# A change to a kernel

A Trainium2 kernel in raw Bass. Each change is traced through the code before it is run; then its result is given, and at the end why.

## The inputs

From the reference program:

~~~python
kernel_name = 'mk_cond_seq_d2_seqx_r8_2ebdb4'
~~~

The reference program's inputs, by name, type and shape:

~~~text
x: float32 [8, 128, 144]
cond_1152: float32 [8, 144]
L0_cond_W_qkv: float32 [144, 432]
L0_cond_b_qkv: float32 [432]
L0_cond_W_proj: float32 [144, 144]
L0_cond_b_proj: float32 [144]
L0_cond_W_fc1: float32 [144, 576]
L0_cond_b_fc1: float32 [576]
L0_cond_W_fc2: float32 [576, 144]
L0_cond_b_fc2: float32 [144]
L0_cond_W_ada: float32 [144, 864]
L0_cond_b_ada: float32 [864]
L1_cond_qkv_w: float32 [144, 432]
L1_cond_qkv_b: float32 [432]
L1_cond_out_w: float32 [144, 144]
L1_cond_out_b: float32 [144]
L1_cond_w1: float32 [144, 576]
L1_cond_b1: float32 [576]
L1_cond_w2: float32 [576, 144]
L1_cond_b2: float32 [144]
L1_cond_ada_w: float32 [144, 864]
L1_cond_ada_b: float32 [864]
~~~

## The kernel

This version passes the check below. Parts that the changes do not touch are left out, as marked.

~~~python
import concourse.bass as bass
from concourse import mybir
from contextlib import ExitStack
def dit_two_blocks(nc, x, cond_t, w_ada, w_qkv, w_proj, w_fc1, w_fc2, marks, out):
    F32 = mybir.dt.float32
    F32R = mybir.dt.float32r
    ALU = mybir.AluOpType
    ACT = mybir.ActivationFunctionType
    AX = mybir.AxisListType
    B, T, C = x.shape
    L = w_qkv.shape[0]
    P = 128
    H = 16
    D = C // H
    R = C - P
    F = w_fc1.shape[2]
    MT = -(-F // P)
    FR = F - (MT - 1) * P
    HP = P // 4
# ... lines 20 to 22 left out
    BANK = 512
# ... lines 24 to 27 left out
    ADA = 6 * C
    AC = ADA // 4
    LO_R, HI_R, ONES, LO_A = C, C + R, C + 2 * R, 2 * P
    MAX_HI, MAX_LO = 3 * D, 3 * D + 1
    ctx = ExitStack()
    with ctx:
        def sb(name, shape, dt=F32):
            return ctx.enter_context(nc.sbuf_tensor(name, shape, dt))
        def sem(name):
            return ctx.enter_context(nc.semaphore(name))
        X = sb("X", [P, B, C])
        MOD1 = sb("MOD1", [P, B, 3 * C])
        MOD2 = sb("MOD2", [P, B, 3 * C])
        consts = sb("consts", [P, P + 1])
        ident, low_row = consts[:, 0:P], consts[:, P:P + 1]
        ident_r = sb("ident_r", [P, P], F32R)
        cT = sb("cT", [P, 2, B])
        ce = sb("ce", [P, 2, B])
        cr = sb("cr", [P, 2, B])
        cs = sb("cs", [P, 2, HP])
        wada = sb("wada", [P, L, 2, ADA])
        ada = sb("ada", [P, L, AC])
        raw_q = sb("raw_q", [P, 2, 3 * C])
        wq = sb("wq", [P, 3, 3 * C], F32R)
        raw_1 = sb("raw_1", [P, 2, MT * P])
        w1 = sb("w1", [P, 3, MT * P], F32R)
        split_hi = sb("split_hi", [P, MT * P], F32R)
        split_lo = sb("split_lo", [P, MT * P])
        w2 = sb("w2", [P, MT, C])
        wp = sb("wp", [P, 2, C])
        bst = sb("bst", [P, 2, 6])
        mv = sb("mv", [P, 2, 2])
        veps = sb("veps", [P, 2])
# ... lines 61 to 66 stand in the diff
        h1m = sb("h1m", [P, 2, C])
        hf = sb("hf", [P, 2, C])
        HS = sb("HS", [P, 2, 3 * P], F32R)
        HT = sb("HT", [P, 3, T], F32R)
        HTM = sb("HTM", [P, NG, 3, GB * T], F32R)
        QK = sb("QK", [P, 3, 2, H * HP], F32R)
        V = sb("V", [P, 4, H * HP])
# ... lines 74 to 79 left out
        warm = sb("warm", [P, BANK], F32R)
# ... lines 81 to 85 left out
        GE = sb("GE", [P, NG, MT, GB * T])
        S1 = ctx.enter_context(nc.psum_tensor("S1", [P, 2 * BANK], F32))
        S2 = ctx.enter_context(nc.psum_tensor("S2", [P, 2 * BANK], F32))
# ... lines 89 to 96 stand in the diff
        wada_rest_in = [sem(f"wada{i}_rest_in") for i in range(L)]
        raw_q_in = sem("raw_q_in")
# ... lines 99 to 106 stand in the diff
        ada_out = [sem(f"ada{i}_out") for i in range(L)]
        dve_step = sem("dve_step")
        pool_step = sem("pool_step")
        cleared = sem("cleared")
        warm_ready = sem("warm_ready")
        wp_cleared = sem("wp_cleared")
        pool_cleared = sem("pool_cleared")
        dve_cleared = sem("dve_cleared")
# ... lines 115 to 118 left out
        ada_ready = sem("ada_ready")
        masked = sem("masked")
        wq_hi = sem("wq_hi")
        wq_ready = sem("wq_ready")
        w1_hi = sem("w1_hi")
        w1_ready = sem("w1_ready")
        stats_done = sem("stats_done")
        scaled = sem("scaled")
        rstd_done = sem("rstd_done")
        h_ready = sem("h_ready")
        hs_hi = sem("hs_hi")
        hs_lo = sem("hs_lo")
        t1_done = sem("t1_done")
        ht_evac = sem("ht_evac")
        qkv_done = sem("qkv_done")
# ... lines 134 to 160 left out
        def fc2_bank(l, b):
            return b7 if l == L - 1 and b % 2 else b4
        def s1_bank(b, half):
            return S2 if b == 0 and half == 1 else S1
        def heads(ap):
            return ap.rearrange("p (h r) -> p h r", r=HP)
        def by_row(ap):
            return ap.rearrange("p (g j r) -> p j g r", r=HP, g=G)
        FIRST, LAST = -3, B + 1
        def norms(i):
            if i < B - 4:
                return [i + 3]
# ... lines 173 to 178 stand in the diff
        @block.sync
        def _(sp):
            def load(to, frm, s):
                sp.dma_start(to, frm).then_inc(s, 16)
            def load_split(raw, w, l, n, s):
                load(raw[:, 0, 0:n], w[l, 0:P, :], s)
                load(raw[0:w.shape[1] - P, 1, 0:n], w[l, P:, :], s)
            def load_ada(l, half):
                cols = slice(half * 3 * C, (half + 1) * 3 * C)
                load(wada[:, l, 0, cols], w_ada[l, 0:P, cols], wada_in[2 * l + half])
            def store_ada(l):
                sp.wait_ge(ada_ready, l + 1)
                load(ada_dram[l, :, :].rearrange("b (g c) -> g b c", g=4), ada[:, l, :], ada_out[l])
            def load_mods(mod, l, b0, b1, half, s):
                load(mod[:, b0:b1, :],
                     ada_dram[l, b0:b1, half * 3 * C:(half + 1) * 3 * C].partition_broadcast(P), s)
# ... lines 195 to 200 stand in the diff
                    sp.wait_ge(proj_done, B * l)
                else:
                    sp.wait_ge(wp_cleared, 1)
                load(wp[:, 0, :], w_proj[l, 0:P, :], wp_in)
                load(wp[0:R + 1, 1, :], w_proj[l, P:C + 1, :], wp_in)
            def load_fc1(l):
                if l > 0:
                    sp.wait_ge(w1_ready, l)
                load_split(raw_1, w_fc1, l, F, raw_1_in)
            def load_fc2(l):
                if l > 0:
                    sp.wait_ge(fc2_done, B * l)
                load(w2[:, 0:MT - 1, :], w_fc2[l, 0:(MT - 1) * P, :].rearrange("(m p) c -> p m c", p=P), w2_in)
                load(w2[0:FR + 1, MT - 1, :], w_fc2[l, (MT - 1) * P:F + 1, :], w2_in)
            def load_mod1(l):
                sp.wait_ge(ada_out[l], 16)
# ... lines 217 to 224 stand in the diff
            def load_mod2(l, pair):
                if l > 0 and pair == 0:
# ... lines 227 to 245 stand in the diff
            load_fc1(0)
            load_proj(0)
            for l in range(L):
                for b in range(B):
                    sp.wait_ge(kt_evac, B * l + b + 1)
# ... lines 251 to 261 left out
            for b in range(B):
                sp.wait_ge(x2_done, B * (L - 1) + b + 1)
                load(out[b, :, :], X[:, b, :], out_done)
            sp.wait_ge(out_done, 16 * B)
        @block.gpsimd
        def _(pool):
            steps, masks = [0], [0]
            def link(ins):
                steps[0] += 1
                ins.then_inc(pool_step, 1)
                pool.wait_ge(pool_step, steps[0])
            def low_weights(l, part, raw, w, n, hi, ready):
                pieces = [slice(c, min(c + P, n)) for c in range(0, n, P)]
                if part == 0:
                    pool.wait_ge(hi, 2 * l + 1)
                    for c in pieces:
                        last = nc.gpsimd.tensor_scalar(split_lo[:, c], split_hi[:, c].bitcast(F32), low_row, 1.0,
                                                       ALU.mult, ALU.mult)
                    last.then_inc(masked, 1)
                elif part == 1:
                    masks[0] += 1
                    pool.wait_ge(masked, masks[0])
                    for c in pieces:
                        nc.gpsimd.tensor_tensor(w[:, 2, c], raw[:, 1, c], split_lo[:, c], ALU.subtract)
                else:
                    pool.wait_ge(hi, 2 * l + 2)
# ... lines 288 to 293 stand in the diff
                nc.gpsimd.tensor_tensor(rstd[:, q % 2:q % 2 + 1], veps[:, q % 2:q % 2 + 1], mhalf[:],
                                        ALU.pow).then_inc(rstd_done, 1)
            def modulate(q, l, b):
                k = slice(q % 2, q % 2 + 1)
# ... lines 298 to 307 stand in the diff
                hs, h = HS[:, q % 2, :], hf[:, q % 2, :]
                pool.wait_ge(hs_hi, q + 1)
                nc.gpsimd.tensor_tensor(hs[:, LO_A:LO_A + P], h[:, 0:P], hs[:, 0:P].bitcast(F32), ALU.subtract)
                nc.gpsimd.tensor_tensor(hs[:, LO_R:LO_R + R], h[:, P:C], hs[:, P:C].bitcast(F32), ALU.subtract)
                nc.gpsimd.tensor_copy(hs[:, HI_R:HI_R + R], hs[:, P:C].bitcast(F32)).then_inc(hs_lo, 1)
            def add_residual(n, b):
                pool.wait_ge(mul_done, n + 1)
                nc.gpsimd.tensor_tensor(X[:, b, :], X[:, b, :], tmp[:, n % 2, :], ALU.add).then_inc(x1_done, 1)
            def slot(l, i):
                q0, n = 2 * B * l, B * l + i
                for q in norms(i):
                    inv_std(q0 + q)
                for q in norms(i):
                    if q < B:
                        modulate(q0 + q, l, q)
                if 2 <= i < 5:
                    low_weights(l, i - 2, raw_1, w1, MT * P, w1_hi, w1_ready)
                if 6 <= i < 9 and l + 1 < L:
                    low_weights(l + 1, i - 6, raw_q, wq, 3 * C, wq_hi, wq_ready)
                for q in norms(i):
# ... lines 328 to 344 stand in the diff
                    for i in range(FIRST, 0):
                        slot(l + 1, i)
# ... lines 347 to 354 stand in the diff
            def high_part(q):
                act.wait_ge(h_ready, q + 1)
                if q >= 2:
                    act.wait_ge(t1_done, q - 1)
                nc.scalar.copy(HS[:, q % 2, 0:C], hf[:, q % 2, :]).then_inc(hs_hi, 1)
            def evac_ht(q, n):
                act.wait_ge(t1_done, q + 1)
                if n > 0:
                    act.wait_ge(qkv_done, n)
                nc.scalar.copy(HT[:].rearrange("p k t -> p (k t)"), b5[:, 0:3 * T]).then_inc(ht_evac, 1)
            def split_qkv(n):
                act.wait_ge(qkv_done, n + 1)
                if n >= 3:
                    act.wait_ge(t3_done, n - 2)
                if n >= 4:
                    act.wait_ge(pv_done[1], n - 3)
                for k, slot in ((0, 0), (1, D)):
                    src = b5[:, k * C:(k + 1) * C].rearrange("p (h d) -> p h d", d=D)
                    dst = heads(QK[:, n % 3, k, :])[:, :, slot:slot + 2 * D].rearrange("p h (s d) -> p h s d", d=D)
                    nc.scalar.copy(dst, src.unsqueeze(2).broadcast_to([P, H, 2, D]))
                nc.scalar.copy(heads(V[:, n % 4, :])[:, :, 0:D],
                               b5[:, 2 * C:3 * C].rearrange("p (h d) -> p h d", d=D)).then_inc(split_done, 1)
            def evac_q1(n):
                act.wait_ge(tq_done, n + 1)
                if n >= 2:
                    act.wait_ge(s1_done[1], n - 1)
                nc.scalar.copy(Q1T[:, n % 2, :], b7[:]).then_inc(q1_evac, 1)
            def evac_q2(n):
# ... lines 383 to 385 left out
                nc.scalar.copy(Q2T[:], b6[:]).then_inc(q2_evac, 1)
# ... lines 387 to 392 left out
            def evac_ot(n):
# ... lines 394 to 396 left out
                nc.scalar.copy(OT[:], b7[:, 0:2 * T]).then_inc(ot_evac, 1)
            def evac_o(n):
# ... lines 399 to 401 left out
                nc.scalar.copy(oT[:].rearrange("p k t -> p (k t)"), b4[:, 0:2 * T]).then_inc(o_evac, 1)
            def evac_htm(q, n):
# ... lines 404 to 407 left out
                nc.scalar.copy(HTM[:, g, :, c:c + T],
                               b5[:, 0:3 * T].rearrange("p (k t) -> p k t", k=3)).then_inc(ht_evac, 1)
            def gelu(gg, g, m):
# ... lines 411 to 413 left out
                rows = P if m < MT - 1 else FR
                nc.scalar.activation(GE[0:rows, g, m, :], fc1_bank[(MT * g + m) % 4][0:rows, :],
                                     ACT.Gelu_apprx_tanh).then_inc(gelu_done, 1)
            def finish_ada(l):
                act.wait_ge(ada_mm, l + 1)
                nc.scalar.copy(ada[:, l, :], ada_bank[l][:, 0:AC]).then_inc(ada_ready, 1)
            def slot(l, i):
                q0, n0 = 2 * B * l, B * l
                for q in transposes(i)[0:1]:
                    if q < B:
                        evac_ht(q0 + q, n0 + q)
                    else:
# ... lines 426 to 434 stand in the diff
                    high_weights(i - 1, l, raw_1, w1, MT * P, raw_1_in, w1_hi)
                if i in (6, 7) and l + 1 < L:
                    if i == 6:
                        act.wait_ge(qkv_done, n0 + B)
                    high_weights(i - 6, l + 1, raw_q, wq, 3 * C, raw_q_in, wq_hi)
                if 0 <= i - 1 < B:
                    exp_half(n0 + i - 1, 0)
                if 0 <= i + 2 < B:
                    split_qkv(n0 + i + 2)
                if l + 1 < L and i == B - 1:
                    finish_ada(l + 1)
                if 0 <= i - 2 < B:
# ... lines 447 to 453 stand in the diff
                if 0 <= i < B:
                    evac_q2(n0 + i)
                if 0 <= i - 1 < B:
                    evac_ot(n0 + i - 1)
                for q in split_norms(i)[1]:
                    high_part(q0 + q)
                for q in transposes(i)[1:]:
                    evac_htm(q0 + q, n0 + q - B)
# ... lines 462 to 480 stand in the diff
                q0, n0 = 2 * B * l + B, B * l
                gelu(NG * l, 0, 3)
                high_part(q0 + B - 1)
# ... lines 484 to 486 left out
                for m in range(MT):
                    gelu(NG * l + 1, 1, m)
                    if l + 1 < L and m - 3 in range(FIRST, 0):
                        slot(l + 1, m - 3)
        @block.vector
        def _(dve):
            steps = [0]
            def link(ins):
                steps[0] += 1
                ins.then_inc(dve_step, 1)
                dve.wait_ge(dve_step, steps[0])
            def norm_stats(q, b):
                if q >= 2:
                    dve.wait_ge(h_ready, q - 1)
                link(nc.vector.bn_stats(bst[:, q % 2, :], X[:, b, :]))
                nc.vector.bn_aggr(mv[:, q % 2, :], bst[:, q % 2, :]).then_inc(stats_done, 1)
            def scale_mlp(q, l, b):
                dve.wait_ge(stats_done, q + 1)
                dve.wait_ge(mod2_in[b // 2], 16 * (l + 1))
                nc.vector.scalar_tensor_tensor(out=h1m[:, q % 2, :], in0=X[:, b, :], scalar=mv[:, q % 2, 0:1],
                                               in1=MOD2[:, b, C:2 * C],
                                               op0=ALU.subtract, op1=ALU.mult).then_inc(scaled, 1)
            def shift_mlp(q, l, b):
                dve.wait_ge(scaled, B * l + b + 1)
                dve.wait_ge(rstd_done, q + 1)
                dve.wait_ge(h_ready, q)
                dve.wait_ge(hs_lo, q - 1)
# ... lines 514 to 528 stand in the diff
                dve.wait_ge(hs_hi, q + 1)
                dve.wait_ge(hs_lo, q)
                nc.vector.tensor_tensor(hs[:, LO_A:LO_A + P], h[:, 0:P], hs[:, 0:P].bitcast(F32), ALU.subtract)
                nc.vector.tensor_tensor(hs[:, LO_R:LO_R + R], h[:, P:C], hs[:, P:C].bitcast(F32), ALU.subtract)
                nc.vector.tensor_copy(hs[:, HI_R:HI_R + R], hs[:, P:C].bitcast(F32)).then_inc(hs_lo, 1)
# ... lines 534 to 544 stand in the diff
                    v = heads(QK[:, n % 3, k, :])
                    last = nc.vector.tensor_tensor(v[:, :, slot:slot + D],
                                                   b5[:, k * C:(k + 1) * C].rearrange("p (h d) -> p h d", d=D),
                                                   v[:, :, D:2 * D].bitcast(F32), ALU.subtract)
                last.then_inc(lo_done, 1)
            def evac_kt(n):
                dve.wait_ge(tk_done, n + 1)
                if n >= 3:
                    dve.wait_ge(s2_done[1], n - 2)
                nc.vector.tensor_copy(KT[:, n % 3, :], b6[:]).then_inc(kt_evac, 1)
            def neg_max(b, n, half):
                dve.wait_ge(s1_done[half], n + 1)
                if n >= 2:
                    dve.wait_ge(nm_done, n - 1)
                nc.vector.tensor_reduce(nm[:, n % 2, half * H // 2:(half + 1) * H // 2],
                                        s1_bank(b, half)[:].rearrange("p (h t) -> p h t", t=T), AX.X, ALU.max,
                                        negate=True).then_inc(max_done[half], 1)
            def split_max(n):
                v = by_row(QK[:, n % 3, 0, :])
                m = nm[:, n % 2, :].rearrange("p (j g) -> p j g", g=G).unsqueeze(3)
                dve.wait_ge(max_done[1], n + 1)
                link(nc.vector.tensor_copy(v[:, :, :, MAX_HI:MAX_HI + 1], m))
                nc.vector.tensor_tensor(v[:, :, :, MAX_LO:MAX_LO + 1], m, v[:, :, :, MAX_HI:MAX_HI + 1].bitcast(F32),
                                        ALU.subtract).then_inc(nm_done, 1)
            def normalise(n):
                v = b4[:, 0:2 * T].rearrange("p (a r) -> p a r", r=HP)[:, :, 0:2 * ODD].rearrange(
# ... lines 571 to 573 left out
                link(nc.vector.reciprocal(r, v[:, :, :, D:D + 1]))
                if n > 0:
                    dve.wait_ge(t5_done, n)
                nc.vector.tensor_tensor(o[:, 0:C].rearrange("p (a k d) -> p a k d", d=D, k=2), v[:, :, :, 0:D],
                                        r.broadcast_to([P, H // 2, 2, D]), ALU.mult).then_inc(norm_done, 1)
            def gate(n, b):
# ... lines 580 to 582 left out
                nc.vector.tensor_tensor(tmp[:, n % 2, :], b4[:, 2 * T:2 * T + C], MOD1[:, b, 2 * C:3 * C],
                                        ALU.mult).then_inc(mul_done, 1)
            def residual2(l, b):
                n = B * l + b
                dve.wait_ge(fc2_done, n + 1)
                nc.vector.tensor_tensor(tmp2[:, n % 2, :], fc2_bank(l, b)[:, 0:C], MOD2[:, b, 2 * C:3 * C],
                                        ALU.mult).then_inc(mul2_done, 1)
                dve.wait_ge(mul2_done, n + 1)
                nc.vector.tensor_tensor(X[:, b, :], X[:, b, :], tmp2[:, n % 2, :], ALU.add).then_inc(x2_done, 1)
            def stats(l, q):
                n = B * l
# ... lines 594 to 600 stand in the diff
            def slot(l, i):
# ... lines 602 to 616 stand in the diff
                    if q >= B:
                        scale_mlp(q0 + q, l, q - B)
                        shift_mlp(q0 + q, l, q - B)
                if l > 0 and i == 0:
                    residual2(l - 1, GB)
                if 0 <= i + 2 < B:
                    low_qk(n + 2)
                if 0 <= i and i + 1 < B:
                    neg_max(i + 1, n + 1, 0)
                if l > 0 and i in (0, 1):
                    residual2(l - 1, GB + 2 * i + 1)
                for q in split_norms(i)[1]:
                    scale_mlp(q0 + q, l, q - B)
                    shift_mlp(q0 + q, l, q - B)
                if 0 <= i - 2 < B:
# ... lines 632 to 645 stand in the diff
            link(nc.vector.reciprocal(cr[:], ce[:]))
# ... lines 647 to 666 stand in the diff
                low_part(2 * B * (l + 1) - 1)
                if l + 1 < L:
                    residual2(l, 0)
                    stats(l + 1, 0)
                    for i in range(FIRST, 0):
                        slot(l + 1, i)
# ... lines 673 to 676 left out
        def _(pe):
            def keep_warm(bank, times):
                for _ in range(times):
                    nc.tensor.matmul(bank[:], warm[:, 0:P], warm[:], start=True, stop=True)
            def transpose_h(q):
                pe.wait_ge(hs_lo, q + 1)
                for k in range(3):
                    last = nc.tensor.transpose(b5[:, k * T:(k + 1) * T].bitcast(F32R),
                                               HS[:, q % 2, k * P:(k + 1) * P], ident_r[:])
                last.then_inc(t1_done, 1)
# ... lines 687 to 692 stand in the diff
                pairs = ((0, 0), (0, 1), (1, 2), (2, 0))
                for k, (h, w) in enumerate(pairs):
                    last = nc.tensor.matmul(b5[:, 0:3 * C], HT[:, h, :], wq[:, w, :], start=(k == 0), stop=(k == 3))
                last.then_inc(qkv_done, 1)
            def transpose_k(l, b, n):
                pe.wait_ge(lo_done, n + 1)
                if b >= 2:
# ... lines 700 to 707 stand in the diff
                last.then_inc(tk_done, 1)
            def transpose_q(b, n):
                if b >= 3:
# ... lines 711 to 716 stand in the diff
                last.then_inc(tq_done, 1)
            def rows_of(half, k, rows=HP):
                return slice(HP * (2 * half + k), HP * (2 * half + k) + rows)
# ... lines 720 to 733 left out
            def first_scores(n):
                if n == 0:
                    pe.wait_ge(ada_ready, 1)
                else:
                    pe.wait_ge(gelu_done, MT * NG * (n // B))
                    pe.wait_ge(max_done[1], n)
                pe.wait_ge(kt_evac, n + 1)
                pe.wait_ge(q1_evac, n + 1)
                for g in range(G):
                    for half in range(2):
                        max_scores(0, n, half, g)
# ... lines 745 to 768 left out
            def transpose_q2(b, n):
                pe.wait_ge(kt_evac, n + 2 if b + 1 < B else n + 1)
                keep_warm(b6, 2)
# ... lines 772 to 776 left out
            def values(b, n, half):
# ... lines 778 to 783 left out
                for k in range(2):
                    for g in range(G):
                        j = 2 * half + k
                        h, p = G * g + j, G * j + g
                        last = nc.tensor.matmul(b7[HP * g:HP * (g + 1), half * T:(half + 1) * T],
                                                V[:, n % 4, HP * h - ODD * k:HP * (h + 1) - ODD * k],
                                                Pr[:, p * T:(p + 1) * T], start=(k == 0), stop=(k == 1))
                last.then_inc(pv_done[half], 1)
            def transpose_ot(l, b, n):
# ... lines 793 to 795 left out
                elif l > 0:
                    pe.wait_ge(mul2_done, n)
                for half in range(2):
                    by_half = b4[:, 0:2 * T].rearrange("p (g a r) -> p a g r", a=2, r=HP)
                    last = nc.tensor.transpose(by_half[:, half, :, :], OT[:, half * T:(half + 1) * T], ident)
                last.then_inc(t4_done, 1)
            def transpose_o(n):
                pe.wait_ge(norm_done, n + 1)
                for k in range(2):
                    last = nc.tensor.transpose(b4[:, k * T:(k + 1) * T], o[:, k * P:(k + 1) * P], ident)
                last.then_inc(t5_done, 1)
            def project(l, b, n):
# ... lines 808 to 810 left out
                for k in range(2):
                    last = nc.tensor.matmul(b4[:, 2 * T:2 * T + C], oT[:, k, :], wp[:, k, :],
                                            start=(k == 0), stop=(k == 1))
                last.then_inc(proj_done, 1)
            def fc1(l, g, m):
# ... lines 816 to 821 left out
                elif k == 0:
                    pe.wait_ge(max_done[1], B * (l + 1))
                elif k == 2:
                    pe.wait_ge(exp_done[1], B * (l + 1))
                pairs = ((0, 0), (0, 2), (1, 0), (2, 1))
                for s, (w, h) in enumerate(pairs):
                    last = nc.tensor.matmul(fc1_bank[k % 4], w1[:, w, m * P:(m + 1) * P], HTM[:, g, h, :],
                                            start=(s == 0), stop=(s == 3))
                last.then_inc(fc1_done, 1)
            def fc2(l, b, n):
# ... lines 832 to 835 left out
                elif l < L - 1:
                    pe.wait_ge(mul2_done, n)
                elif b >= 2:
                    pe.wait_ge(mul2_done, n - 1)
                c = (b % GB) * T
                for m in range(MT):
                    if b % GB == 0:
                        pe.wait_ge(gelu_done, MT * (NG * l + g) + m + 1)
                    rows = P if m < MT - 1 else FR + 1
# ... lines 845 to 850 stand in the diff
                pe.wait_ge(wada_rest_in[l], 16)
                for k, rows in enumerate((P, R + 2)):
                    for g in range(4):
                        last = nc.tensor.matmul(ada_bank[l][HP * g:HP * (g + 1), 0:AC], cs[0:rows, k, :],
                                                wada[0:rows, l, k, AC * g:AC * (g + 1)],
                                                start=(k == 0), stop=(k == 1))
                last.then_inc(ada_mm, 1)
            def slot(l, i):
# ... lines 859 to 861 left out
                for q in transposes(i)[0:1]:
                    if 1 <= q <= B:
                        pe.wait_ge(lo_done, n - i + q)
                    elif q > 0 or l > 0:
                        pe.wait_ge(ht_evac, q0 + q)
                    if l + 1 < L and i == B:
                        pe.wait_ge(ada_ready, l + 2)
                    transpose_h(q0 + q)
                if 0 <= i + 1 < B:
# ... lines 871 to 886 stand in the diff
                if l > 0 and i == 0:
                    fc2(l - 1, GB, n - B + GB)
                if i == B:
                    pair_x(i, n)
                if i == LAST:
# ... lines 892 to 898 left out
                if i > 0 and 0 <= i + 2 < B:
                    qkv(l, i + 2, q0 + i + 2, n + 2)
# ... lines 901 to 918 left out
                    transpose_h(q0 + q)
                if 0 <= i - 1 < B:
# ... lines 921 to 938 stand in the diff
                q0, n0 = 2 * B * l, B * l
                pe.wait_ge(ht_evac, q0 + 2 * B - 2)
# ... lines 941 to 949 left out
                if l + 1 < L:
                    slot(l + 1, -2)
                    fc2(l, 3, n0 + 3)
                    slot(l + 1, -1)
# ... lines 954 to 960 left out
def kernel(**inputs):
# ... lines 962 to 965 left out
    def by_layer(names, rows):
        return np.stack([np.concatenate(rows(np.asarray(inputs[w]), np.asarray(inputs[b])[None, :])) for w, b in names])
# ... lines 968 to 979 left out
    marks = np.zeros((128, 129), np.float32)
    marks[:, 0:128] = np.eye(128, dtype=np.float32)
    marks[2 * rest:3 * rest, 128] = 1.0
    marks[3 * rest + 1, 128] = 1.0
    arrays = {
        "x": x,
        "cond_t": np.ascontiguousarray(np.asarray(inputs["cond_1152"]).T),
# ... lines 987 to 991 left out
        "marks": marks,
# ... lines 993 to 1000 left out
~~~

## The check

Each version is built for the chip and then run in the instruction-level simulator with its race detector on. The run must end, and the outputs must be finite and agree with the reference within bounds. A version can fail by a data race, a semaphore race, a deadlock, NaN or inf, wrong values, a read of memory that it has not written, or a refusal by the build. The simulator fills memory that was never written with NaN and refuses most reads of bytes that still belong to an earlier tile. The race detector takes semaphore waits and drains, with what follows from them, as order. Queue order serves between TensorE's matmuls and transposes, except in the row-tile case below; on another engine it does not order a compute instruction's write after an earlier compute instruction's read, whatever the distance. It also counts as data races, when nothing orders them, two engines on one PSUM bank and 32-partition quadrant, reads included; two matmuls from different row tiles of one tiling mode into one bank and quadrant; and two Pool instructions in which different Q7 cores both read or both write the same 16 partitions, the cores being counted from each operand's start partition. A wait on an engine's compute instruction covers its earlier compute instructions. Most reads of SBUF or PSUM bytes last written under another tensor's name are refused, padding included.

## Change 1, to the kernel above

~~~diff
--- before.py
+++ after.py
@@ -61,6 +61,7 @@
         rstd = sb("rstd", [P, 2])
         shift0 = sb("shift0", [P, 2])
         mhalf = sb("mhalf", [P, 1])
+        neg_low = sb("neg_low", [P, 1])
         table = sb("table", [P, 1])
         h1 = sb("h1", [P, C])
         h2 = sb("h2", [P, C])
@@ -89,8 +90,9 @@
         b4, b5, b6, b7 = (ctx.enter_context(nc.psum_tensor(f"bank{i}", [P, BANK], F32)) for i in (4, 5, 6, 7))
         fc1_bank = [S1[:, 0:BANK], S1[:, BANK:], S2[:, 0:BANK], S2[:, BANK:]]
         ada_bank = [fc1_bank[0], b5]
+        first_mods_bank = [b6, b7, b4]
         ada_dram = nc.dram_tensor("ada_scratch", (L, HP, ADA), F32, kind="Internal").ap()
-        x_in = [sem("x_first_in"), sem("x_rest_in")]
+        x_in = [sem("x_first_in"), sem("x_second_in"), sem("x_rest_in")]
         const_in = sem("const_in")
         cond_in = sem("cond_in")
         wada_in = [sem(f"wada{i}_in") for i in range(2 * L)]
@@ -99,8 +101,8 @@
         raw_1_in = sem("raw_1_in")
         w2_in = sem("w2_in")
         wp_in = sem("wp_in")
-        mod1_first = sem("mod1_first")
-        mod1_first_mm = sem("mod1_first_mm")
+        mods_mm = sem("mods_mm")
+        wq_rest_ready = sem("wq_rest_ready")
         mod1_in = [sem(f"mod1_{b}_in") for b in (0, 2, 4)]
         mod2_in = [sem(f"mod2_{i}_in") for i in range(B // 2)]
         out_done = sem("out_done")
@@ -173,6 +175,7 @@
             return {B - 4: [B - 1, B], B: [i + 4, i + 5], B + 1: [i + 5]}.get(i, [i + 4])
         def split_norms(i):
             return (norms(i), []) if i == B else (norms(i)[0:1], norms(i)[1:])
+        FIRST_NORMS = 3
         def transposes(i):
             return norms(i - 1) if i > FIRST else []
         block = ctx.enter_context(nc.Block())
@@ -195,6 +198,7 @@
             def load_qkv(l):
                 if l > 0:
                     sp.wait_ge(wq_ready, l)
+                    sp.wait_ge(wq_rest_ready, 1)
                 load_split(raw_q, w_qkv, l, 3 * C, raw_q_in)
             def load_proj(l):
                 if l > 0:
@@ -217,8 +221,6 @@
                 if l > 0:
                     sp.wait_ge(mul_done, B * (l - 1) + GB)
                 for k, (b0, b1) in enumerate(((0, 2), (2, 4), (4, B))):
-                    if l == 0 and k == 0:
-                        continue
                     if l > 0 and b1 == B:
                         sp.wait_ge(mul_done, B * l)
                     load_mods(MOD1, l, b0, b1, 0, mod1_in[k])
@@ -227,19 +229,15 @@
                     sp.wait_ge(mul2_done, B * l)
                 load_mods(MOD2, l, 2 * pair, 2 * pair + 2, 1, mod2_in[pair])
             load_ada(0, 0)
-            sp.wait_ge(cleared, 1)
-            load(cT[:, 0, :], cond_t[0:P, :], cond_in)
-            load(cT[0:R, 1, :], cond_t[P:C, :], cond_in)
             load(wada[0:R + 2, 0, 1, :], w_ada[0, P:, :], wada_rest_in[0])
-            load_ada(0, 1)
-            load(X[:, 0, :], x[0, :, :], x_in[0])
             sp.wait_ge(cleared, 2)
             load_qkv(0)
-            load(consts[:], marks, const_in)
+            load_ada(0, 1)
+            for k, (b0, b1) in enumerate(((1, FIRST_NORMS), (FIRST_NORMS, B))):
+                load(X[:, b0:b1, :], x[b0:b1, :, :].rearrange("b t c -> t b c"), x_in[k + 1])
             load(wada[0:R + 2, 1, 1, :], w_ada[1, P:, :], wada_rest_in[1])
             for half in range(2):
                 load_ada(1, half)
-            load(X[:, 1:B, :], x[1:B, :, :].rearrange("b t c -> t b c"), x_in[1])
             store_ada(0)
             load_mod1(0)
             sp.wait_ge(cleared, 3)
@@ -288,6 +286,13 @@
                     for c in pieces:
                         last = nc.gpsimd.tensor_tensor(w[:, 1, c], raw[:, 0, c], w[:, 0, c].bitcast(F32), ALU.subtract)
                     last.then_inc(ready, 1)
+            def low_weights_first():
+                n = 3 * C
+                pool.wait_ge(wq_hi, 1)
+                for c in range(0, n, C):
+                    last = nc.gpsimd.tensor_tensor(wq[:, 1, c:c + C], raw_q[:, 0, c:c + C], wq[:, 0, c:c + C].bitcast(F32),
+                                                   ALU.subtract)
+                last.then_inc(wq_ready, 1)
             def inv_std(q):
                 pool.wait_ge(stats_done, q + 1)
                 link(nc.gpsimd.tensor_scalar(veps[:, q % 2:q % 2 + 1], mv[:, q % 2, 1:2], 1.0, EPS, ALU.mult, ALU.add))
@@ -298,10 +303,7 @@
                 pool.wait_ge(rstd_done, q + 1)
                 link(nc.gpsimd.tensor_scalar(shift0[:, k], mv[:, q % 2, 0:1], rstd[:, k], -1.0, ALU.mult, ALU.mult))
                 link(nc.gpsimd.tensor_scalar(h1[:], X[:, b, :], rstd[:, k], shift0[:, k], ALU.mult, ALU.add))
-                if l == 0 and b < 2:
-                    pool.wait_ge(mod1_first, b + 1)
-                else:
-                    pool.wait_ge(mod1_in[min(b // 2, 2)], 16 * l if b < 2 else 16 * (l + 1))
+                pool.wait_ge(mod1_in[min(b // 2, 2)], 16 * (l + 1))
                 link(nc.gpsimd.tensor_tensor(h2[:], h1[:], MOD1[:, b, C:2 * C], ALU.mult))
                 nc.gpsimd.tensor_tensor(hf[:, q % 2, :], h2[:], MOD1[:, b, 0:C], ALU.add).then_inc(h_ready, 1)
             def low_part(q):
@@ -328,17 +330,18 @@
                     low_part(q0 + q)
                 if 0 <= i - 2 < B:
                     add_residual(n - 2, i - 2)
-            nc.gpsimd.memset(warm[:].bitcast(F32), 0.0).then_inc(warm_ready, 1)
             nc.gpsimd.memset(mhalf[:], -0.5)
             link(nc.gpsimd.memset(V[:], 0.0))
             nc.gpsimd.memset(V[:].rearrange("p a (h r) -> p (a h) r", r=HP)[:, :, D:D + 1], 1.0)
             nc.gpsimd.memset(GE[:, :, MT - 1, :], 1.0).then_inc(pool_cleared, 1)
             inv_std(0)
-            low_part(0)
-            slot(0, FIRST + 1)
+            low_weights_first()
+            for q in range(1, FIRST_NORMS):
+                inv_std(q)
+                low_part(q)
             pool.wait_ge(const_in, 16)
             for l in range(L):
-                for i in range(-1 if l == 0 else 0, LAST + 1):
+                for i in range(LAST + 1):
                     slot(l, i)
                 inv_std(2 * B * (l + 1) - 1)
                 if l + 1 < L:
@@ -347,8 +350,8 @@
         @block.scalar
         def _(act):
             def high_weights(part, l, raw, w, n, arrived, hi):
+                act.wait_ge(arrived, 32 * (l + 1))
                 if part == 0:
-                    act.wait_ge(arrived, 32 * (l + 1))
                     nc.scalar.copy(split_hi[:, 0:n], raw[:, 1, 0:n]).then_inc(hi, 1)
                 else:
                     nc.scalar.copy(w[:, 0, 0:n], raw[:, 0, 0:n]).then_inc(hi, 1)
@@ -426,9 +429,6 @@
                         evac_htm(q0 + q, n0 + q - B)
                 if i == LAST:
                     nc.scalar.activation(table[:], mhalf[:], ACT.Gelu_apprx_tanh)
-                if l == 0 and i == -2:
-                    act.wait_ge(mod1_first_mm, 2)
-                    nc.scalar.copy(MOD1[:, 1, :], b7[:, 0:3 * C]).then_inc(mod1_first, 1)
                 if 0 <= i + 1 < B:
                     evac_q1(n0 + i + 1)
                 if i in (1, 2):
@@ -447,7 +447,7 @@
                     evac_o(n0 + i - 2)
                 for q in split_norms(i)[0]:
                     high_part(q0 + q)
-                if i == 0:
+                if l > 0 and i == 0:
                     nc.scalar.activation(table[:], mhalf[:], ACT.Exp)
                 if 0 <= i - 1 < B:
                     exp_half(n0 + i - 1, 1)
@@ -462,19 +462,26 @@
                 if i == LAST:
                     for m in range(3):
                         gelu(NG * l, 0, m)
+            nc.scalar.dma_start(cT[:, 0, :], cond_t[0:P, :]).then_inc(cond_in, 16)
+            act.wait_ge(cleared, 1)
+            nc.scalar.dma_start(cT[0:R, 1, :], cond_t[P:C, :]).then_inc(cond_in, 16)
+            nc.scalar.dma_start(X[:, 0, :], x[0, :, :]).then_inc(x_in[0], 16)
+            nc.scalar.dma_start(consts[:], marks).then_inc(const_in, 16)
             act.wait_ge(cond_in, 32)
             nc.scalar.activation(ce[:], cT[:], ACT.Exp, scale=-1.0).then_inc(silu_e, 1)
-            for part in range(2):
+            for part in (1, 0):
                 high_weights(part, 0, raw_q, wq, 3 * C, raw_q_in, wq_hi)
-            act.wait_ge(mod1_first_mm, 1)
-            nc.scalar.copy(MOD1[:, 0, :], b6[:, 0:3 * C]).then_inc(mod1_first, 1)
             act.wait_ge(dve_cleared, 1)
-            slot(0, FIRST)
+            high_part(0)
             finish_ada(0)
-            act.wait_ge(dve_cleared, 2)
+            evac_ht(0, 0)
+            high_part(1)
             act.wait_ge(pool_cleared, 1)
-            for i in (-2, -1):
-                slot(0, i)
+            split_qkv(0)
+            evac_q1(0)
+            evac_ht(1, 1)
+            high_part(2)
+            split_qkv(1)
             for l in range(L):
                 for i in range(LAST + 1):
                     slot(l, i)
@@ -514,15 +521,18 @@
                 nc.vector.scalar_tensor_tensor(out=hf[:, q % 2, :], in0=h1m[:, q % 2, :], scalar=rstd[:, q % 2:q % 2 + 1],
                                                in1=MOD2[:, b, 0:C],
                                                op0=ALU.mult, op1=ALU.add).then_inc(h_ready, 1)
-            def modulate_first():
-                dve.wait_ge(stats_done, 1)
-                dve.wait_ge(mod1_first, 1)
-                link(nc.vector.scalar_tensor_tensor(out=h1m[:, 0, :], in0=X[:, 0, :], scalar=mv[:, 0, 0:1],
-                                                    in1=MOD1[:, 0, C:2 * C],
+            def modulate_first(q):
+                k, bank = q % 2, first_mods_bank[q]
+                dve.wait_ge(stats_done, q + 1)
+                dve.wait_ge(mods_mm, q + 1)
+                link(nc.vector.scalar_tensor_tensor(out=h1m[:, k, :], in0=X[:, q, :], scalar=mv[:, k, 0:1],
+                                                    in1=bank[:, C:2 * C],
                                                     op0=ALU.subtract, op1=ALU.mult))
-                dve.wait_ge(rstd_done, 1)
-                nc.vector.scalar_tensor_tensor(out=hf[:, 0, :], in0=h1m[:, 0, :], scalar=rstd[:, 0:1],
-                                               in1=MOD1[:, 0, 0:C],
+                dve.wait_ge(rstd_done, q + 1)
+                if q >= 2:
+                    dve.wait_ge(hs_lo, q - 1)
+                nc.vector.scalar_tensor_tensor(out=hf[:, k, :], in0=h1m[:, k, :], scalar=rstd[:, k:k + 1],
+                                               in1=bank[:, 0:C],
                                                op0=ALU.mult, op1=ALU.add).then_inc(h_ready, 1)
             def low_part(q):
                 hs, h = HS[:, q % 2, :], hf[:, q % 2, :]
@@ -534,11 +544,8 @@
             def low_weights_first():
                 n = 3 * C
                 dve.wait_ge(wq_hi, 2)
-                link(nc.vector.tensor_scalar(split_lo[:, 0:n], split_hi[:, 0:n].bitcast(F32), low_row, 1.0,
-                                             ALU.mult, ALU.mult))
-                nc.vector.tensor_tensor(wq[:, 2, :], raw_q[:, 1, :], split_lo[:, 0:n], ALU.subtract)
-                nc.vector.tensor_tensor(wq[:, 1, :], raw_q[:, 0, :], wq[:, 0, :].bitcast(F32),
-                                        ALU.subtract).then_inc(wq_ready, 1)
+                nc.vector.scalar_tensor_tensor(out=wq[:, 2, :], in0=split_hi[:, 0:n].bitcast(F32), scalar=neg_low[:],
+                                               in1=raw_q[:, 1, :], op0=ALU.mult, op1=ALU.add).then_inc(wq_rest_ready, 1)
             def low_qk(n):
                 dve.wait_ge(split_done, n + 1)
                 for k, slot in ((0, 2 * D), (1, 0)):
@@ -594,7 +601,7 @@
                 if q >= B:
                     dve.wait_ge(x1_done, n + q - B + 1)
                 elif l == 0:
-                    dve.wait_ge(x_in[min(q, 1)], 16)
+                    dve.wait_ge(x_in[0 if q == 0 else 1 if q < FIRST_NORMS else 2], 16)
                 else:
                     dve.wait_ge(x2_done, n - B + q + 1)
                 norm_stats(2 * B * l + q, q % B)
@@ -602,15 +609,15 @@
                 q0, n = 2 * B * l, B * l + i
                 if l > 0 and i < 0:
                     residual2(l - 1, i + 4)
-                if 0 <= i + 1 < B:
+                if 0 <= i + 1 < B and (l > 0 or i > 0):
                     evac_kt(n + 1)
-                if i == 0:
+                if l > 0 and i == 0:
                     neg_max(i, n, 0)
                 if l > 0 and i == 1:
                     residual2(l - 1, GB + 2)
                 if 0 <= i - 2 < B:
                     normalise(n - 2)
-                if 0 <= i < B:
+                if 0 <= i < B and (l > 0 or i > 0):
                     neg_max(i, n, 1)
                     split_max(n)
                 for q in split_norms(i)[0]:
@@ -632,14 +639,19 @@
                     gate(n - 2, i - 2)
                 for q in norms(i + 1) if i < LAST else [2 * B - 1]:
                     stats(l, q)
-            nc.vector.memset(cT[:], 0.0).then_inc(cleared, 1)
+            nc.vector.memset(cT[:, 1, :], 0.0).then_inc(cleared, 1)
             nc.vector.memset(raw_q[:, 1, :], 0.0).then_inc(cleared, 1)
+            nc.vector.memset(warm[:].bitcast(F32), 0.0).then_inc(warm_ready, 1)
             nc.vector.memset(cs[:, 0, :], 0.0)
             nc.vector.memset(cs[:, 1, :], 1.0)
             nc.vector.memset(raw_1[:], 0.0).then_inc(cleared, 1)
             nc.vector.memset(wp[:, 1, :], 0.0).then_inc(wp_cleared, 1)
-            link(nc.vector.memset(HS[:].bitcast(F32), 0.0))
-            nc.vector.memset(HS[:, :, ONES:ONES + 2].bitcast(F32), 1.0).then_inc(dve_cleared, 1)
+            nc.vector.memset(HS[:, :, ONES + 2:LO_A].bitcast(F32), 0.0)
+            nc.vector.memset(HS[:, :, ONES:ONES + 2].bitcast(F32), 1.0)
+            for third in range(3):
+                for k, fill in ((0, 0.0), (1, 1.0)):
+                    last = nc.vector.memset(heads(QK[:, third, k, :])[:, :, MAX_HI:HP].bitcast(F32), fill)
+            last.then_inc(dve_cleared, 1)
             dve.wait_ge(cond_in, 32)
             dve.wait_ge(silu_e, 1)
             link(nc.vector.tensor_scalar_add(ce[:], ce[:], 1.0))
@@ -647,20 +659,29 @@
             for r, k in ((P, 0), (R, 1)):
                 last = nc.vector.tensor_tensor(cs[0:r, k, 0:B], cT[0:r, k, :], cr[0:r, k, :], ALU.mult)
             last.then_inc(silu_done, 1)
-            nc.vector.memset(QK[:, :, 0, :].bitcast(F32), 0.0)
             stats(0, 0)
-            link(nc.vector.memset(QK[:, :, 1, :].bitcast(F32), 0.0))
-            for third in range(3):
-                last = nc.vector.memset(heads(QK[:, third, 1, :])[:, :, MAX_HI:MAX_LO + 1].bitcast(F32), 1.0)
-            last.then_inc(dve_cleared, 1)
-            modulate_first()
             dve.wait_ge(const_in, 16)
             nc.vector.tensor_copy(ident_r[:], ident).then_inc(ident_ready, 1)
+            link(nc.vector.tensor_scalar(neg_low[:], low_row, -1.0, None, ALU.mult))
+            modulate_first(0)
+            low_part(0)
+            stats(0, 1)
             low_weights_first()
+            modulate_first(1)
+            stats(0, 2)
+            low_qk(0)
+            modulate_first(2)
+            evac_kt(0)
             link(nc.vector.memset(o[:], 0.0))
             nc.vector.memset(o[:, C:C + 1], 1.0)
+            stats(0, 3)
+            neg_max(0, 0, 0)
+            low_qk(1)
+            neg_max(0, 0, 1)
+            split_max(0)
+            evac_kt(1)
             for l in range(L):
-                for i in range(FIRST if l == 0 else 0, LAST + 1):
+                for i in range(LAST + 1):
                     slot(l, i)
                 scale_mlp(2 * B * (l + 1) - 1, l, B - 1)
                 shift_mlp(2 * B * (l + 1) - 1, l, B - 1)
@@ -687,6 +708,7 @@
             def qkv(l, b, q, n):
                 if b == 0:
                     pe.wait_ge(wq_ready, l + 1)
+                    pe.wait_ge(wq_rest_ready, 1)
                 pe.wait_ge(ht_evac, q + 1)
                 if b > 2:
                     keep_warm(b5, 1)
@@ -700,8 +722,6 @@
                     pe.wait_ge(q2_evac, n - 1)
                 if b == 1:
                     pe.wait_ge(kt_evac, n)
-                if b == 0 and l == 0:
-                    pe.wait_ge(mod1_first, 1)
                 for g in range(G):
                     last = nc.tensor.transpose(b6[:, g * T:(g + 1) * T].bitcast(F32R),
                                                QK[:, n % 3, 1, g * P:(g + 1) * P], ident_r[:])
@@ -711,6 +731,8 @@
                     pe.wait_ge(ot_evac, n - 2)
                 elif b > 0:
                     pe.wait_ge(q1_evac, n)
+                elif n == 0:
+                    pe.wait_ge(h_ready, 2)
                 for g in range(G):
                     last = nc.tensor.transpose(b7[:, g * T:(g + 1) * T].bitcast(F32R),
                                                QK[:, n % 3, 0, g * P:(g + 1) * P], ident_r[:])
@@ -845,6 +867,14 @@
                     last = nc.tensor.matmul(fc2_bank(l, b)[:, 0:C], GE[0:rows, g, m, c:c + T], w2[0:rows, m, :],
                                             start=(m == 0), stop=(m == MT - 1))
                 last.then_inc(fc2_done, 1)
+            def first_mods(b):
+                if b == 0:
+                    pe.wait_ge(wada_in[0], 16)
+                    pe.wait_ge(wada_rest_in[0], 16)
+                for k, rows in enumerate((P, R + 2)):
+                    last = nc.tensor.matmul(first_mods_bank[b][:, 0:2 * C], cs[0:rows, k, b:b + 1].broadcast_to([rows, P]),
+                                            wada[0:rows, 0, k, 0:2 * C], start=(k == 0), stop=(k == 1))
+                last.then_inc(mods_mm, 1)
             def ada_columns(l):
                 for half in range(2):
                     pe.wait_ge(wada_in[2 * l + half], 16)
@@ -871,16 +901,9 @@
                     transpose_q(i + 1, n + 1)
                 if l > 0 and i in (-2, -1):
                     fc1(l - 1, 1, i + 4)
-                if l == 0 and i == -2:
-                    pe.wait_ge(ada_ready, 1)
-                    for g in range(2):
-                        row = HP * g + 1
-                        last = nc.tensor.matmul(b7[:, AC * g:AC * (g + 1)], ident[:, row:row + 1].broadcast_to([P, P]),
-                                                ada[:, 0, :], start=True, stop=True)
-                    last.then_inc(mod1_first_mm, 1)
                 if l > 0 and i == 1:
                     fc2(l - 1, GB + 2, n - 1 - B + GB + 2)
-                if i == 0:
+                if l > 0 and i == 0:
                     first_scores(n)
                 if i <= 0 and 0 <= i + 2 < B:
                     qkv(l, i + 2, q0 + i + 2, n + 2)
@@ -921,18 +944,26 @@
                     for half in range(2):
                         values(i - 1, n - 1, half)
             pe.wait_ge(warm_ready, 1)
-            keep_warm(b4, 10)
+            spare = fc1_bank[3]
+            keep_warm(spare, 7)
             pe.wait_ge(silu_done, 1)
-            pe.wait_ge(wada_in[0], 16)
-            pe.wait_ge(wada_rest_in[0], 16)
-            for k, rows in enumerate((P, R + 2)):
-                last = nc.tensor.matmul(b6[:, 0:3 * C], cs[0:rows, k, 0:1].broadcast_to([rows, P]),
-                                        wada[0:rows, 0, k, 0:3 * C], start=(k == 0), stop=(k == 1))
-            last.then_inc(mod1_first_mm, 1)
+            first_mods(0)
+            first_mods(1)
             ada_columns(0)
             pe.wait_ge(ident_ready, 1)
-            slot(0, -2)
-            slot(0, -1)
+            transpose_h(0)
+            keep_warm(spare, 2)
+            qkv(0, 0, 0, 0)
+            first_mods(2)
+            keep_warm(spare, 2)
+            transpose_k(0, 0, 0)
+            transpose_q(0, 0)
+            transpose_h(1)
+            first_scores(0)
+            pe.wait_ge(h_ready, 3)
+            keep_warm(b4, 1)
+            qkv(0, 1, 1, 1)
+            keep_warm(b4, 2)
             for l in range(L):
                 for i in range(LAST + 1):
                     slot(l, i)
~~~

### Trace

1. Hunks in order.
   - `neg_low` [P,1] is added.
   - `first_mods_bank = [b6, b7, b4]` is added. `x_in` grows to three semaphores.
   - `mod1_first` and `mod1_first_mm` give way to `mods_mm` and `wq_rest_ready`. `FIRST_NORMS = 3` is new.
   - SP: `load_qkv` waits one more semaphore, `load_mod1` no longer skips pair 0 at l=0, and the X loads split at 1:3 and 3:B.
   - Pool: it gets its own `low_weights_first`, `modulate` always waits `mod1_in`, the `warm` memset leaves, and the prologue is written out by hand.
   - ScalarE: four DMAs are issued here, the weight halves are swapped, the MOD1 copies are gone, and the prologue is written out.
   - VectorE: `modulate_first(q)` reads PSUM, the HS and QK memsets are narrower, and the prologue covers evac_kt 0 and 1 and the maxima of sample 0.
   - PE: `first_mods`, new waits in `qkv` and `transpose_q`, a written-out prologue, and `keep_warm` on `fc1_bank[3]`.

2. Sizes. The index use (`residual2` on 5, 6 and 7, with GB=4) gives B=8. D=9, C=144 and R=16 fit "r8" and 1152/8. Then ONES=176, LO_A=256, MAX_HI=27, HP=32 and 3C=432.

3. Do the smaller memsets leave holes?
   - HS: 0:144 is written by `high_part`, 144:176 by `low_part`, 176:178 gets ones, 178:256 gets zeros, and 256:384 is written by `low_part`. All columns are covered.
   - QK: 0:27 comes from `split_qkv` and `low_qk`, and 27:32 is filled. The K side now holds 1.0 in 29:32, but the Q side holds 0.0 there, so the products are zero.
   - `act.wait_ge(dve_cleared, 1)` precedes the first writes.

4. Is cT ready? Its first half is loaded on all 128 rows. The second is zeroed, and `act.wait_ge(cleared, 1)` precedes its DMA. `cond_in` at 32 means both landed. raw_q waits for `cleared` 2 and raw_1 for 3. No hole.

5. Weights. ScalarE runs part 1 (`wq[:, 0]`, wq_hi=1), then part 0 (`split_hi`, wq_hi=2); each waits for raw_q_in at 32. Pool waits for 1 and subtracts into `wq[:, 1]`. VectorE waits for 2 and computes raw - low*hi through the linked `neg_low`. `qkv` waits for both ready semaphores, and so does the raw_q reload. The value equals the old one. The next `split_hi` write follows `qkv_done`, so that reader is covered.

6. PSUM banks.
   - b6: `modulate_first(0)` reads it. `transpose_k` writes it after lo_done>=1, which comes from a later VectorE instruction.
   - b7: `transpose_q` waits for h_ready>=2, the increment that ends `modulate_first(1)`.
   - b4: `pe.wait_ge(h_ready, 3)` stands before `keep_warm(b4, 1)`.
   - S1 holds ada; `first_scores(0)` waits for ada_ready.
   - Each stt takes only one PSUM tensor input, which is legal.

7. Same-engine reuse on VectorE.
   - `h1m[:, 0]` is rewritten in `modulate_first(2)`. Its reader in call 0 raised h_ready to 1, and `stats(0, 2)` waits for h_ready>=1.
   - `hf[:, 0]` is rewritten after hs_lo>=1.
   - `mv[:, 0]` is free after rstd_done>=1. `rstd[:, 0]` is rewritten by Pool after stats_done>=3, which covers call 0.

8. Can the prologue lock? VectorE reaches `low_qk(0)`, which needs split_done 1. That needs qkv_done 1, then ht_evac 1, t1_done 1 and hs_lo 1, all earlier. `modulate_first(2)` needs mods_mm 3, which PE gives after `qkv(0)`, and rstd_done 3, which Pool gives after `low_part(1)` with hs_hi 2. `first_scores(0)` needs kt_evac 1 and q1_evac 1; both engines get there. `evac_kt(1)` needs tk_done 2 from PE slot 0, whose `transpose_k` waits for lo_done 2 and kt_evac 1. Both come earlier. No cycle shows.

9. Semaphore owners. In the prologue hs_lo is raised by VectorE once, then by Pool. Pool's `low_part(1)` waits for hs_hi 2, which follows h_ready 2, which follows VectorE's `low_part(0)`. h_ready passes to Pool at q=3 behind stats_done 4. Both are ordered.

10. Who orders the MOD1 contents now? At l=0, samples 0 and 1 were formerly written by two ScalarE copies, and `mod1_first` was waited on. Now a DMA fills `MOD1[:, 0:2, :]` and raises `mod1_in[0]`. The readers left at l=0 are the gates: `gate(0, 0)` and `gate(1, 1)` read `MOD1[:, b, 2 * C:3 * C]`.

11. Which wait covers `mod1_in[0]`? Pool's `modulate` waits for `mod1_in[min(b // 2, 2)]`, but Pool starts at slot 0, so at l=0 it runs only for b=3 (index 1), then b=4 to 7 (index 2). Index 0 is first waited at l=1, value 32. `modulate_first` waits for `mods_mm`, `stats_done`, `rstd_done`, `hs_lo` and, through `link`, `dve_step` only.

12. Could the left-out lines 580 to 582 of `gate` hold that wait? In the passing code `mod1_in[0]` got no increment at l=0, and its first one came from `load_mod1(1)` behind `mul_done` at least GB = 4. A wait for it in gate 0 or 1 would have hung that code, since the gates themselves raise `mul_done`. The unchanged gate therefore cannot wait on it for n=0 or 1, nor can any other unchanged line ahead of it.

13. Does another completion stand in? `mod1_in[1]` belongs to a later DMA on the same SP queue, and Pool waits for it. The Trainium skill's DMA page, under HWDGE ordering and "Two DMAs through the same engine are not ordered", says completion is not FIFO per issuing engine, and that the ordering a kernel has is the DMA's own completion semaphore. ada_out precedes the load, so it orders the DRAM source only. The gate's path through proj_done, the norms and the softmax of sample 0 never passes through `mod1_in[0]`.

14. Remaining places. For b=2, gate 2 reads a range under `mod1_in[1]`. Pool waits for that one before h_ready 4, and later VectorE work such as the h_ready waits in stats follows it. X 1:3 and 3:8 match `x_in` 1 and 2. At l=1, 16*(l+1)=32 matches two loads of each pair.

15. Weighing: the banks, the prologue order and the weights hold as printed. The fault is the MOD1 pair 0 DMA against the first two VectorE gates, with no semaphore path between them on any schedule. The data probably lands early enough that the numbers look right, so the expected report is a race. The doubt left is whether the detector takes DMAs of one queue as ordered. The forecast is a data race.

Verdict before the run: it fails with a data race (chance of passing: 15 in 100).

### Result

The version passed the check. It also gave the right result on a Trainium2 chip.

## Why change 1 passed

A near version failed with a data race:

~~~text
PsumBankConflict: PSUM bank conflict (core 0): PE WRITE(bank5) and the earlier Activation READ(bank5) both use PSUM bank 5, partitions 0-31, and nothing orders them: the earlier instruction is Activation instruction #16 and engine PE is only synchronized with Activation instructions through #15.
Prior Instruction I-627 : ACT TensorCopy wait:S[qkv_done]>=1 out=[dt.float32r@HT_set:[[384, 128], [1, 384]]] in=[dt.float32@bank5_set:[[512, 128], [1, 384]]]  update:S[ht_evac]++1
[cut]
~~~

From that version to this one:

~~~diff
--- before.py
+++ after.py
@@ -961,5 +961,6 @@
             transpose_h(1)
             first_scores(0)
-            keep_warm(b5, 1)
+            pe.wait_ge(h_ready, 3)
+            keep_warm(b4, 1)
             qkv(0, 1, 1, 1)
             keep_warm(b4, 2)
~~~

The near version broke on bank 5. `transpose_h(1)` fills b5, and `evac_ht(1, 1)` reads it on ScalarE. After `first_scores(0)`, PE holds `pe.wait_ge(q1_evac, n + 1)`. That covers ScalarE only through `evac_q1(0)`, likely the message's #15, while the copy after it is likely #16, the named `ht_evac` copy. `keep_warm(b5, 1)` then wrote the bank with no wait on that copy. Here the warming goes to b4, and the next b5 write is `qkv(0, 1, 1, 1)`, behind `pe.wait_ge(ht_evac, q + 1)`, value 2. b4 held the modulation of sample 2, so its VectorE reader, `modulate_first(2)`, must be finished before `keep_warm(b4, 1)`. `pe.wait_ge(h_ready, 3)` says so directly; the wait for `kt_evac` at 1 in `first_scores(0)` already covers it, because `evac_kt(0)` follows `modulate_first(2)` on VectorE. The checker's stated rule decides this: two engines on one bank and quadrant need order.

The other tight place is MOD1 pair 0. Pool's `modulate` for b=3 waits for `mod1_in[1]`, then raises h_ready to 4. VectorE waits for that in `stats(0, 5)`, before `gate(0, 0)`. Both loads span 128 partitions, which the Trainium skill's DMA page gives as k = 16. It says each increment lands only after that SDMA engine's earlier writes. The later load's full count thus likely covers the earlier load. How the detector models this is not printed.

The trace in hindsight. Step 13 went wrong: "completion is not FIFO per issuing engine" was applied without its condition. The Trainium skill's example is a later DMA on one engine after an earlier one on 16. For equal k = 16 the same paragraph gives order: the semaphore write lands "only after every earlier write from that SDMA engine". Both loads use `load_mods` with `partition_broadcast(P)` into all 128 partitions, which was never counted. The page's advice to wait on the first DMA's own semaphore is safer, but its absence did not prove a race.

Step 14 walked the needed chain for gate 2 (`mod1_in[1]`, h_ready 4, the h_ready wait in stats) and did not notice that it also precedes gates 0 and 1. Step 15 then called the race present on every schedule while leaving the detector's treatment of one queue open.

Step 6 checked b6, b7, b4 and S1 but skipped b5, the bank of the near failure. Its closing line was printed in `qkv`.

To carry over. When a change drops the wait on one DMA's semaphore, check whether the full count of a later DMA on the same queue is waited for and whether both use the same SDMA engines before calling a race. When a warming matmul is added, list every last reader of its bank.
